# A change to a kernel

A Trainium2 kernel in Tile. Each change is traced through the code before it is run; then its result is given, and at the end why.

## The inputs

From the reference program:

~~~python
kernel_name = 'mk_adj_resnorm_d4_adj_256_c5a1b3'
~~~

The reference program's inputs, by name, type and shape:

~~~text
x: float32 [3327, 256]
adj: float32 [3327, 3327]
L0_gnn_W: float32 [256, 512]
L1_gnn_gcn_w: float32 [256, 256]
L1_gnn_gcn_b: float32 [256]
L1_gnn_ln_g: float32 [256]
L1_gnn_ln_b: float32 [256]
L1_gnn_w_in: float32 [256, 1024]
L1_gnn_conv_w: float32 [512, 4]
L1_gnn_conv_b: float32 [512]
L1_gnn_w_xp: float32 [512, 48]
L1_gnn_w_dt: float32 [16, 512]
L1_gnn_b_dt: float32 [512]
L1_gnn_A_log: float32 [512, 16]
L1_gnn_D_skip: float32 [512]
L1_gnn_w_out: float32 [512, 256]
L2_gnn_W: float32 [256, 256]
L2_gnn_attn_src: float32 [1, 256]
L2_gnn_attn_dst: float32 [1, 256]
L3_gnn_W1: float32 [64, 256]
L3_gnn_W2: float32 [64, 64]
L3_gnn_W3: float32 [64, 256]
L3_gnn_U1: float32 [2, 256, 256]
L3_gnn_U2: float32 [2, 256, 256]
L3_gnn_ln_g: float32 [256]
L3_gnn_ln_b: float32 [256]
~~~

## The kernel

This version passes the check below. Parts that the changes do not touch are left out, as marked.

~~~python
import math
from contextlib import ExitStack, nullcontext
import concourse.bass as bass
import concourse.tile as tile
from concourse import mybir
from concourse.masks import make_identity
from concourse._compat import with_exitstack
F32 = mybir.dt.float32
BF16 = mybir.dt.bfloat16
I32 = mybir.dt.int32
AF = mybir.ActivationFunctionType
ALU = mybir.AluOpType
AX = mybir.AxisListType
PSUM = bass.MemoryType.PSUM
DRAM = bass.MemoryType.DRAM
P = 128
# ... lines 17 to 21 left out
WC = 512
DI = 512
NG = DI // P
DS = 16
# ... lines 26 to 38 left out
def gnn_kernel(ctx: ExitStack, tc: tile.TileContext, n: int, a: dict, out: bass.AP):
# ... lines 40 to 42 left out
    consts = ctx.enter_context(tc.tile_pool(name="consts", bufs=1))
    keep = ctx.enter_context(tc.tile_pool(name="keep", bufs=1))
    small = ctx.enter_context(tc.tile_pool(name="small", bufs=4))
# ... lines 46 to 53 left out
    def load(pool, name):
        t = pool.tile(list(a[name].shape), F32, name=name)
# ... lines 56 to 62 left out
    def rstd_of(dst, var):
        std = small.tile([P, var.shape[1]], F32, name="std")
        nc.scalar.activation(std, var, AF.Sqrt, bias=eps_t)
# ... lines 66 to 70 left out
    def standardize(dst, y, mean, rstd):
        nc.vector.tensor_scalar(dst, y, mean, rstd, op0=ALU.subtract, op1=ALU.mult)
# ... lines 73 to 78 left out
    def transposed(pool, psum, src, name):
        pt = psum.tile([P, D // P, P], F32, name="ps")
# ... lines 81 to 83 left out
        nc.scalar.copy(t, pt)
        return t
    def aggregate(atp, psum, it, rhs, cols, jh=JH, source=None):
# ... lines 87 to 91 left out
            at = atp.tile([P, jh, P], F32, name="at")
# ... lines 93 to 97 left out
    def attend(pool, psum, w, rhs):
        acc = psum.tile([P, D], F32, name="acc")
        for j0 in range(0, nt, 4):
            m = min(4, nt - j0)
            pt = psum.tile([P, 4, P], F32, name="ps")
# ... lines 103 to 105 left out
            nc.scalar.copy(wt[:, :m, :], pt[:, :m, :])
# ... lines 107 to 111 left out
    def projections(wpool, psum):
# ... lines 113 to 116 left out
        for k in range(2):
            pt = psum.tile([DA, P], F32, name="ps")
            nc.tensor.transpose(pt, w1[:, k, :], ident)
            wt = wpool.tile([DA, P], F32, name=f"w1t{k}")
            nc.scalar.copy(wt, pt)
            pw = psum.tile([P, DA], F32, name="ps")
            nc.tensor.matmul(pw, wt, w2, start=True, stop=True)
            for h in range(2):
                nc.scalar.copy(wkq[h][:, k, (1 - h) * DA:(2 - h) * DA], pw)
    with tc.tile_pool(name="l1b", bufs=1) as wpool, tc.tile_pool(name="l1at", bufs=2) as l1at:
        X0 = F[:, :, :D]
        with tc.tile_pool(name="l0", bufs=1) as pool, tc.tile_pool(name="l0w", bufs=2) as work, \
                tc.tile_pool(name="l0at", bufs=4) as atp, \
                tc.tile_pool(name="l0p", bufs=2, space=PSUM) as psum:
            xa = pool.tile([P, nt, D + 1], F32, name="xa")
            nc.vector.memset(xa[:, :, D:], 1.0)
            for it in range(nt):
                if it:
                    acc = aggregate(atp, psum, it, xa, D + 1)
                else:
                    acc = aggregate(atp, psum, it, xa, D + 1, J0, a["x"])
                    w0 = load(pool, "w0")
                xt = work.tile([P, D // P, P], F32, name="xt")
                nc.sync.dma_start(xt, a["xT"][:, :, it * P:(it + 1) * P])
                deg = small.tile([P, 1], F32, name="deg")
                nc.vector.tensor_scalar_add(deg, acc[:, D:D + 1], 1.0)
                nc.vector.reciprocal(rdeg[:, it:it + 1], deg)
                m = work.tile([P, D], F32, name="m")
                nc.vector.tensor_scalar_mul(m, acc[:, :D], rdeg[:, it:it + 1])
                mt = transposed(work, psum, m, "mt")
                po = psum.tile([P, D], F32, name="po")
                for k in range(4):
                    nc.tensor.matmul(po, xt[:, k, :] if k < 2 else mt[:, k - 2, :], w0[:, k, :],
                                     start=(k == 0), stop=(k == 3))
                y = work.tile([P, D], F32, name="y")
                nc.vector.tensor_add(y, po, xa[:, it, :D])
                layernorm(X0[:, it, :], y)
                if it == nt // 2:
                    projections(pool, psum)
# ... lines 156 to 162 stand in the diff
                return tmp.tile([P, NG, 3 + WC], F32, name="t")
            gw = load(wpool, "gcn_w")
            w_dt = wpool.tile([32 * (NG - 1) + DTR, P + D + P], F32, name="w_dt")
            gb, one = w_dt[0:1, P:P + D], w_dt[0:1, P + D:]
            nc.sync.dma_start(gb, bass.AP(tensor=a["gcn_b"].tensor, offset=a["gcn_b"].offset, ap=[[0, 1], [1, D]]))
            nc.vector.memset(one, 1.0)
            def by_channel(name):
                t = wpool.tile([P, D // P], F32, name=name)
                nc.sync.dma_start(t, bass.AP(tensor=a[name].tensor, offset=a[name].offset, ap=[[1, P], [P, D // P]]))
                return t
            g1, b1 = by_channel("ln1_g"), by_channel("ln1_b")
            w_in, conv_w, conv_b, b_dt, d_skip, w_out, A = (
                load(wpool, x) for x in ("w_in", "conv_w", "conv_b", "b_dt", "D_skip", "w_out", "A_log"))
            nc.scalar.activation(A, A, AF.Exp)
            nc.vector.tensor_scalar_mul(A, A, -1.0)
            carry = wpool.tile([P, DS, NG], F32, name="carry")
            nc.vector.memset(carry, 0.0)
            last = wpool.tile([P, NG, 3], F32, name="last")
            nc.vector.memset(last, 0.0)
            w_sp = wpool.tile([P, NG, 32 * (NG - 1) + DTR], F32, name="w_sp")
            nc.vector.memset(w_sp, 0.0)
            for g in range(NG):
                nc.sync.dma_start(w_dt[32 * g:32 * g + DTR, :P], a["w_dt"][:, g * P:(g + 1) * P])
                nc.sync.dma_start(w_sp[:, :, 32 * g:32 * g + DTR], a["w_xp"][:, :, :DTR])
            for k in range(2):
                nc.sync.dma_start(w_sp[:, :, 32 * k + DTR:32 * k + DTR + DS],
                                  a["w_xp"][:, :, DTR + k * DS:DTR + (k + 1) * DS])
            wg = wpool.tile([P, 2, D + 2], F32, name="wg")
            nc.sync.dma_start(wg[:, :, :D], a["gat_w"])
            for k, v in enumerate(("attn_src", "attn_dst")):
                r = scratch()[:, 0, :D]
                nc.sync.dma_start(r, bass.AP(tensor=a[v].tensor, offset=a[v].offset, ap=[[0, P], [1, D]]))
                for i in range(2):
                    scr = scratch()[:, 0, :D]
                    nc.vector.scalar_tensor_tensor(scr, wg[:, i, :D], 1.0, r, op0=ALU.mult, op1=ALU.mult,
                                                   accum_out=wg[:, i, D + k:D + k + 1])
            mhalf = wpool.tile([P, 4], F32, name="mhalf")
            nc.vector.memset(mhalf, -0.5)
            ends = []
            while not ends or ends[-1] < npad:
                prev = ends[-1] if ends else 0
                ends.append(min(npad, prev + min(WC, (len(ends) + 1) * P)))
# ... lines 205 to 210 stand in the diff
            def convolve():
                rest = []
                full = 0
                for it in range(nt):
                    cb = cpsum.tile([P, 2, D], F32, name="cb")
                    acc, tp = cb[:, 0, :], cb[:, 1, :]
                    for j in range(nt):
                        if j % JC == 0:
                            m = min(JC, nt - j)
                            at = l1at.tile([P, JC, P], F32, name="at")
                            nc.sync.dma_start(at[:, :m, :], a["adjT"][it][:, j:j + m, :])
                        nc.tensor.matmul(acc, at[:, j % JC, :], X0[:, j, :], start=(j == 0), stop=(j == nt - 1))
                        if j % JC == JC - 1:
                            if rest:
                                rest.pop(0)()
                            yield full
                    m = cwork.tile([P, D], F32, name="m")
                    nc.scalar.copy(m, acc)
                    if rest:
                        rest.pop(0)()
                    yield full
                    if rest:
                        rest.pop(0)()
                        full += 1
                    for k in range(2):
                        nc.tensor.transpose(tp[:, k * P:(k + 1) * P], m[:, k * P:(k + 1) * P], ident)
                    mt = cwork.tile([P, D], F32, name="m")
                    nc.scalar.copy(mt, tp)
# ... lines 239 to 241 left out
                    h = cwork.tile([P, D], F32, name="hn")
# ... lines 243 to 250 left out
                    def norm(h=h, rs=rs, nb=nb):
                        tc.keep_in_program_order(nc.scalar.activation(h, h, AF.Identity, scale=rs, bias=nb))
                    def turn(it=it, h=h):
                        c = next(x for x in range(nch) if it * P < ends[x])
                        i = it * P - starts[c]
                        if i == 0:
                            hTs[c] = ch.tile([P, D // P, WC], F32, name="hT")
                        pt = psum.tile([P, WC], F32, name="ps")
                        for k in range(2):
                            nc.tensor.transpose(pt[:, k * P:(k + 1) * P], h[:, k * P:(k + 1) * P], ident)
                        for k in range(2):
                            nc.scalar.activation(hTs[c][:, k, i:i + P], pt[:, k * P:(k + 1) * P], AF.Identity,
                                                 scale=g1[:, k:k + 1], bias=b1[:, k:k + 1])
                    rest = [measure, lambda: None, norm, turn]
                    while it == 0 and rest:
                        rest.pop(0)()
# ... lines 267 to 275 left out
            def pump(steps=1, tiles=0):
                nonlocal done
                while steps > 0 or done < min(tiles, nt):
                    t = next(stream, None)
                    if t is None:
                        return values()
                    done, steps = t, steps - 1
            def values():
# ... lines 284 to 288 left out
                pt = psum.tile([P, WC], F32, name="ps")
                for k in range(2):
                    nc.tensor.transpose(pt[:, k * P:(k + 1) * P], X[:, it, k * P:(k + 1) * P], ident)
                xt = cwork.tile([P, D], F32, name="m")
                nc.scalar.copy(xt, pt[:, :D])
                po = psum.tile([P, WC], F32, name="ps")
                for k in range(2):
                    nc.tensor.matmul(po[:, :D + 2], xt[:, k * P:(k + 1) * P], wg[:, k, :], start=(k == 0), stop=(k == 1))
                nc.scalar.copy(col[:, it, :], po[:, D:D + 2])
                g = F[:, it, D:]
                nc.scalar.activation(g, col[:, it, 0:1], AF.Exp, scale=0.2)
                nc.scalar.mul(F[:, it, :D], po[:, :D], g)
            def project(c, g, w):
                ps = psum.tile([P, WC], F32, name="ps")
                for k in range(2):
                    nc.tensor.matmul(ps[:, :w], w_in[:, k, g * P:(g + 1) * P], hTs[c][:, k, :w],
                                     start=(k == 0), stop=(k == 1))
                return ps[:, :w]
            def head(c):
                w = ends[c] - starts[c]
                xc = scratch()
                nc.gpsimd.tensor_copy(xc[:, :, :3], last)
                u = us[c] = ch.tile([P, NG, WC], F32, name="u", bufs=1)[:, :, :w]
                for g in range(NG + 1):
                    if g < NG:
                        nc.scalar.copy(xc[:, g, 3:3 + w], project(c, g, w))
                        nc.scalar.activation(u[:, g, :], xc[:, g, 0:w], AF.Identity, scale=conv_w[:, g, 0:1],
                                             bias=conv_b[:, g:g + 1])
# ... lines 317 to 329 stand in the diff
                                     start=(g == 0), stop=(g == NG - 1))
                left = scratch()[:w_sp.shape[2], 0, :w]
                nc.scalar.copy(left, ps[:w_sp.shape[2], :w])
                bc = rows_of[c] = l1d.tile([2, DS, w], F32, name=f"bc{c}")
                for k in range(2):
                    nc.sync.dma_start(bc[k], left[32 * k + DTR:32 * k + DTR + DS])
                yield None
                v, e = (scratch()[:, :, :w] for _ in range(2))
                for g0 in range(0, NG, 2):
                    pair = [psum.tile([P, WC], F32, name="ps") for _ in range(2)]
                    with tc.high_priority():
                        for g, ps in enumerate(pair, g0):
                            k = slice(32 * g, 32 * g + DTR)
                            nc.tensor.matmul(ps[:, :w], w_dt[k, :P], left[k], start=True, stop=True)
                    for g, ps in enumerate(pair, g0):
# ... lines 345 to 363 stand in the diff
            def gate_input(c, i):
                m = us[c].shape[2] // P
                if i == 0:
                    szs[c] = ch.tile([P, WC // P, DI], F32, name="sz", bufs=1)[:, :m, :]
                ps = psum.tile([P, DI], F32, name="ps")
                for k in range(2):
# ... lines 370 to 410 stand in the diff
                        nc.tensor.matmul(y[:, g * P:(g + 1) * P], h[:, g, i * P:(i + 1) * P], ident, is_transpose=True,
                                         start=(first and g == 0), stop=(last and g == NG - 1))
            def gate(c, ys):
                for i, y in enumerate(ys):
                    nc.vector.tensor_mul(szs[c][:, i, :], y, szs[c][:, i, :])
            def gated(c, i):
                pt = psum.tile([P, NG, P], F32, name="ps")
                for g in range(NG):
                    nc.tensor.transpose(pt[:, g, :], szs[c][:, i, g * P:(g + 1) * P], ident)
                gt = tmp.tile([P, NG, P], F32, name="gt", bufs=1)
                nc.scalar.copy(gt, pt)
                return gt
            def residual(c, i, gt):
                it = starts[c] // P + i
                po = psum.tile([P, WC], F32, name="ps")[:, :D]
                for g in range(NG):
                    nc.tensor.matmul(po, gt[:, g, :], w_out[:, g, :], start=(g == 0), stop=(g == NG - 1))
                nc.vector.tensor_add(X[:, it, :], X0[:, it, :], po)
# ... lines 429 to 438 stand in the diff
                nb = small.tile([P, WC // P], F32, name="nbc")
                nc.gpsimd.tensor_tensor(nb[:, :m], mv[:, :m, 0], rs[:, :m], op=ALU.mult)
                nc.gpsimd.tensor_scalar(nb[:, :m], nb[:, :m], -1.0, None, op0=ALU.mult)
                yield
                for i in range(m):
                    it = starts[c] // P + i
                    x = nc.scalar.activation(X[:, it, :], X[:, it, :], AF.Identity, scale=rs[:, i:i + 1], bias=nb[:, i:i + 1])
                    if i == 0:
                        tc.keep_in_program_order(x)
                nonlocal ready
# ... lines 449 to 509 stand in the diff
                power(rs, mv[:, 1:2])
                nc.gpsimd.tensor_scalar(nb, mv[:, 0:1], rs, -1.0, op0=ALU.mult, op1=ALU.mult)
                nc.scalar.activation(X[:, it, :], X[:, it, :], AF.Identity, scale=rs, bias=nb)
                while valued < ready:
                    values()
                ready = it + 1
            while valued < nt:
                values()
    half = nt // 2 * P
    nseg = npad // SEG
    with tc.tile_pool(name="l3", bufs=1) as pool, tc.tile_pool(name="l3d", bufs=1, space=DRAM) as dram:
        kT = [pool.tile([2 * DA, half], F32, name=f"kT{p}") for p in range(2)]
        qd = [dram.tile([nt, 2 * DA, P], F32, name=f"qd{p}") for p in range(2)]
        mhalf = pool.tile([P, 1], F32, name="mhalf")
        nc.vector.memset(mhalf, -0.5)
        def power(rs, mv):
            nc.gpsimd.tensor_scalar(rs, mv[:, 1:2], EPS, None, op0=ALU.add)
            nc.gpsimd.tensor_tensor(rs, rs, mhalf, op=ALU.pow)
        def key_and_query(work, ps, p, it, xt):
            h, j = divmod(it * P, half)
            for k in range(2):
                nc.tensor.matmul(ps, wkq[h][:, k, :], xt[:, k, :], start=(k == 0), stop=(k == 1))
            key, query = (slice(x * DA, (x + 1) * DA) for x in (h, 1 - h))
            nc.scalar.copy(kT[p][key, j:j + P], ps[key, :])
            q = work.tile([2 * DA, P], F32, name="q")
            nc.scalar.copy(q[query, :], ps[query, :])
            for x in (0, DA):
                nc.sync.dma_start(qd[p][it, x:x + DA, :], q[query, :])
        def layer2_any():
            with tc.tile_pool(name="l2", bufs=1) as pool, tc.tile_pool(name="l2w", bufs=2) as work, \
                    tc.tile_pool(name="l2p", bufs=3, space=PSUM) as psum:
# ... lines 541 to 546 left out
                for it in range(nt):
# ... lines 548 to 551 left out
                    nc.scalar.copy(H[:, it, :], po)
                    for k, v in enumerate((asr, ads)):
# ... lines 554 to 556 left out
                for j0 in range(0, nt, 4):
                    m = min(4, nt - j0)
                    pt = psum.tile([P, 4, P], F32, name="ps")
                    for j in range(m):
                        nc.tensor.transpose(pt[:, j, :], col[:, j0 + j, 0:1].to_broadcast([P, P]), ident)
                    nc.scalar.copy(src[:, j0 * P:(j0 + m) * P], pt[:, :m, :].rearrange("p a b -> p (a b)"))
                for it in range(nt):
# ... lines 564 to 569 left out
                    nc.scalar.activation(sn, src[:, :n], AF.Identity, bias=col[:, it, 1:2])
# ... lines 571 to 575 left out
                    nc.scalar.activation(sn, sn, AF.Exp, bias=neg)
# ... lines 577 to 585 left out
                    nc.scalar.activation(ex, ex, AF.Exp)
                    nc.vector.scalar_tensor_tensor(o, o, 0.0, X[:, it, :], op0=ALU.max, op1=ALU.add)
                    nc.vector.scalar_tensor_tensor(X[:, it, :], ex, -1.0, o, op0=ALU.add, op1=ALU.add)
# ... lines 589 to 594 left out
                    key_and_query(work, psum.tile([P, P], F32, name="ps"), 0, it, xt)
        with tc.tile_pool(name="l2c", bufs=1) as cpool:
            fit = cpool.tile([1, 1], I32, name="fit")
            ats = [cpool.tile([P, min(JH, nt - j0), P], F32, name=f"at{j0}") for j0 in range(0, nt, JH)]
            for k, at in enumerate(ats):
                nc.sync.dma_start(at, a["adjT"][0][:, k * JH:k * JH + at.shape[1], :])
            with tc.tile_pool(name="l2a", bufs=1) as wpool, \
                    tc.tile_pool(name="l2p", bufs=3, space=PSUM) as psum:
# ... lines 603 to 606 left out
                pm = psum.tile([2, P], F32, name="ps")
# ... lines 608 to 612 left out
                ps = psum.tile([1, 1], F32, name="ps")
# ... lines 614 to 618 left out
                nc.scalar.activation(q, col[:, :, 0], AF.Exp, scale=0.8)
                eps = cpool.tile([P, nt], F32, name="eps")
                nc.scalar.activation(eps, col[:, :, 1], AF.Exp, scale=-1.0)
                nc.vector.tensor_scalar_mul(eps, eps, 1e-8)
                r = cpool.tile([P, npad], F32, name="r")
                for j0 in range(0, nt, 4):
                    m = min(4, nt - j0)
                    pt = psum.tile([P, 4, P], F32, name="ps")
                    for j in range(m):
                        nc.tensor.transpose(pt[:, j, :], col[:, j0 + j, 1:2].to_broadcast([P, P]), ident)
                    nc.scalar.activation(r[:, j0 * P:(j0 + m) * P], pt[:, :m, :].rearrange("p a b -> p (a b)"),
                                         AF.Exp, scale=-0.8)
            def layer2():
                with tc.tile_pool(name="l2", bufs=1) as pool, tc.tile_pool(name="l2w", bufs=2) as work, \
                        tc.tile_pool(name="l2at", bufs=4) as atp, \
                        tc.tile_pool(name="l2p", bufs=3, space=PSUM) as psum:
                    def project(it):
                        xt = transposed(work, psum, X[:, it, :], "xt")
                        key_and_query(work, psum.tile([P, P], F32, name="ps"), 0, it, xt)
                    for it in range(nt):
                        acc = psum.tile([P, D + 1], F32, name="acc")
                        for j0 in range(0, nt, JH):
                            m = min(JH, nt - j0)
                            if it:
                                at = atp.tile([P, JH, P], F32, name="at")
# ... lines 644 to 647 left out
                            nc.vector.tensor_tensor(
                                w[:, :m, :], r[:, None, it * P:(it + 1) * P].to_broadcast([P, m, P]),
                                q[:, j0:j0 + m, None].to_broadcast([P, m, P]), op=ALU.max)
# ... lines 651 to 662 left out
                        nc.scalar.activation(ex, ex, AF.Exp)
                        o = work.tile([P, D], F32, name="o")
                        nc.scalar.activation(o, acc[:, :D], AF.Relu, scale=den)
                        nc.vector.scalar_tensor_tensor(o, ex, -1.0, o, op0=ALU.add, op1=ALU.add)
# ... lines 667 to 671 left out
                        nc.gpsimd.tensor_scalar(X[:, it, :], o, mv[:, 0:1], rs, op0=ALU.subtract, op1=ALU.mult)
# ... lines 673 to 681 left out
        for k, x in enumerate((-0.5, -1.0, 0.3, 1.5)):
# ... lines 683 to 689 left out
        if npad > n:
            nc.vector.reduce_sum(valid, ident[:, P - (npad - n):], axis=AX.X)
            nc.vector.tensor_scalar(valid, valid, -1.0, 1.0, op0=ALU.mult, op1=ALU.add)
# ... lines 693 to 697 left out
        here = tc.keep_in_program_order
        def in_order(op):
            return lambda *x, **k: tc.keep_in_program_order(op(*x, **k))
        def scores(work, psum, p, q, e):
            copy = in_order(nc.scalar.copy) if p else nc.scalar.copy
# ... lines 703 to 705 left out
            for c0 in range(0, half, KC):
                pl = psum.tile([P, 2, 512], F32, name="sc", bufs=1)
                ws = [min(KC, n - c0 - h * half) for h in range(2)]
                with tc.high_priority() if not p else nullcontext():
                    for h, w in enumerate(ws):
# ... lines 711 to 716 left out
                if ws[0] == ws[1]:
                    copy(halves[:, :, c0:c0 + ws[0]], pl[:, :, :ws[0]])
                else:
                    for h, w in enumerate(ws):
                        copy(halves[:, h, c0:c0 + w], pl[:, h, :w])
                yield
        def aggregated(atp, psum, it, rhs, each=J3):
# ... lines 724 to 726 left out
                at = atp.tile([P, J3, P], F32, name="at")
# ... lines 728 to 734 left out
        def diffused(work, atp, psum, p, it, out, each=J3):
# ... lines 736 to 738 left out
            if p:
                s = work.tile([P, D], F32, name="s")
                nc.sync.dma_start(s, sd[it])
                nc.gpsimd.tensor_tensor(t, t, s, op=ALU.add)
# ... lines 743 to 746 left out
            nc.vector.scalar_tensor_tensor(d, acc, rd, t, op0=ALU.mult, op1=ALU.add)
            out.append(d)
        def attended(work, psum, e, rhs, tp=2, copy=nc.scalar.copy):
            acc = psum.tile([P, D], F32, name="acc")
            for j0 in range(0, nt, 4):
# ... lines 752 to 756 left out
                copy(wt[:, :m, :], pt[:, :m, :])
# ... lines 758 to 762 left out
        def last_of(steps):
            *_, x = steps
# ... lines 765 to 779 left out
        def crossing(work, v, top, base, lim, add=ALU.add, reached=ALU.is_ge):
            k = top.shape[1]
            cs = work.tile([P, k], F32, name="cs", bufs=1)
            nc.vector.tensor_tensor_scan(cs, ones[:, :k], top, initial=base, op0=ALU.mult, op1=add)
# ... lines 784 to 793 left out
        def search_short(work, sm, e, total, v, kept):
# ... lines 795 to 799 left out
            nc.scalar.activation(e, e, AF.Exp, bias=neg, accum_out=total)
            nc.scalar.activation(top, top, AF.Exp, bias=neg)
# ... lines 802 to 806 left out
        def search_long(work, sm, e, total, v, kept, halves=False):
# ... lines 808 to 814 left out
            here(nc.scalar.activation(junk, e, AF.Exp, bias=neg[:, 0:1], scale=0.5, accum_out=root))
            yield
            here(nc.scalar.activation(e, e, AF.Exp, bias=neg[:, 1:2], accum_out=total))
# ... lines 818 to 827 left out
            here(nc.scalar.activation(junk, e, AF.Relu, bias=nc1, accum_out=f1))
            yield
            here(nc.scalar.activation(junk, e, AF.Sign, bias=c1, scale=-1.0, accum_out=sg))
            yield
            nc.vector.tensor_scalar(k1, sg, -0.5, npad / 2, op0=ALU.mult, op1=ALU.add)
            nc.vector.scalar_tensor_tensor(m1, k1, c1, f1, op0=ALU.mult, op1=ALU.add)
            rc, na = t("rc"), t("na")
            nc.vector.reciprocal(rc, c1)
            nc.vector.tensor_scalar(na, m1, lim, rc, op0=ALU.add, op1=ALU.mult)
            den, nu, p, q = t("den"), t("nu"), t("p"), t("q")
            nc.vector.tensor_scalar(den, k1, 0.5, UNDER, op0=ALU.mult, op1=ALU.add)
            nc.vector.reciprocal(den, den)
            nc.vector.tensor_scalar(nu, na, UNDER, den, op0=ALU.add, op1=ALU.mult)
            nc.vector.tensor_scalar(p, nu, 0.0, 1.0, op0=ALU.max, op1=ALU.add)
# ... lines 842 to 848 left out
            nc.gpsimd.tensor_tensor(big, k1, na, op=ALU.subtract)
            nc.gpsimd.tensor_scalar(big, big, 32.0, HUGE, op0=ALU.is_lt, op1=ALU.mult)
            s, dm, ends, same = t("s"), t("dm"), t1(sm, "ends", 2), t("same")
            nc.gpsimd.tensor_tensor(s, c2, c1, op=ALU.subtract)
            nc.gpsimd.tensor_scalar(same, s, 0.0, None, op0=ALU.is_equal)
            nc.gpsimd.tensor_tensor(s, s, same, op=ALU.add)
            nc.gpsimd.tensor_scalar(ends, factors[:, 2:], k1, 1.0, op0=ALU.mult, op1=ALU.max)
            yield
            here(nc.scalar.activation(junk, e, AF.Relu, bias=nc2, accum_out=f2))
            yield
            here(nc.scalar.activation(junk, e, AF.Sign, bias=c2, scale=-1.0, accum_out=sg))
            yield
            nc.vector.tensor_scalar(k2, sg, -0.5, npad / 2, op0=ALU.mult, op1=ALU.add)
            nc.vector.scalar_tensor_tensor(m2, k2, c2, f2, op0=ALU.mult, op1=ALU.add)
# ... lines 863 to 865 left out
            nc.vector.tensor_scalar(s, s, ends[:, 0:1], ends[:, 1:2], op0=ALU.max, op1=ALU.min)
            nc.vector.reciprocal(s, s)
            c3 = t("c3")
            nc.vector.scalar_tensor_tensor(c3, c2, UNDER, m2, op0=ALU.mult, op1=ALU.add)
            nc.vector.tensor_scalar(c3, c3, lim, s, op0=ALU.add, op1=ALU.mult)
            nc.vector.scalar_tensor_tensor(c3, c3, c2, big, op0=ALU.add, op1=ALU.max)
            rest, base = t("rest"), t("base")
            cand = candidates(work)
            for h, r in enumerate((rest, base)):
# ... lines 875 to 882 left out
            nc.gpsimd.tensor_scalar(base, base, rest, total, op0=ALU.add, op1=ALU.subtract)
# ... lines 884 to 886 left out
            cs = crossing(work, v, top, base, lim, ALU.subtract, ALU.is_le)
# ... lines 888 to 893 left out
            nc.vector.tensor_scalar(upper, upper, v, 0.0, op0=ALU.is_equal, op1=ALU.add, accum_out=r[:, :1])
            nc.vector.tensor_sub(r[:, :1], r[:, 1:], r[:, :1])
            drops = sm.tile([P, 2, 8], F32, name="drop")
            nc.vector.tensor_tensor(drops, count[:, None, :].to_broadcast([P, 2, 8]),
                                    r[:, :, None].to_broadcast([P, 2, 8]), op=ALU.is_ge)
            nc.vector.tensor_scalar(drops, drops, -HUGE, v, op0=ALU.mult, op1=ALU.add)
            sums = t1(sm, "sums", 2)
            for i, c in enumerate((0, half)):
                drop = drops[:, i, :]
                part = e[:, c:c + half]
                with tc.issue_after(bound[0].ins):
# ... lines 905 to 919 left out
        def first(work, psum, it, acc, f, xf):
# ... lines 921 to 924 left out
            for i, v in enumerate((xf, xa)):
# ... lines 926 to 932 left out
            for k in range(4):
                mm = nc.tensor.matmul(ps[:, 0, :], xt[:, k, :], (u1 if k < 2 else u2)[:, 0, k % 2, :],
                                      start=(k == 0), stop=(k == 3))
                if k == 0:
                    tc.keep_in_program_order(mm)
# ... lines 938 to 944 left out
            nc.scalar.copy(Y[:, it, :], ps[:, 1, :])
            nc.scalar.copy(G[:, it, :], pg[:, 0, :])
            key_and_query(work, pg[:, 1, :P], 1, it, xt[:, 2:, :])
            yield
        def second(work, psum, it, acc, f, xf):
            h = work.tile([P, D], F32, name="h")
            nc.vector.scalar_tensor_tensor(h, acc, f, xf, op0=ALU.mult, op1=ALU.add)
            xb = work.tile([P, D], F32, name="t")
            nc.gpsimd.tensor_tensor(xb, X[:, it, :], b3, op=ALU.add)
# ... lines 954 to 958 left out
            nc.gpsimd.tensor_scalar(h, h, mv[:, 0:1], rs, op0=ALU.subtract, op1=ALU.mult)
            nc.gpsimd.tensor_tensor(h, h, g3, op=ALU.mult)
            nc.gpsimd.tensor_tensor(h, h, xb, op=ALU.add)
# ... lines 962 to 969 left out
            here(nc.scalar.activation(h, h, AF.Identity, scale=rs, bias=nb))
# ... lines 971 to 973 left out
        def unresolved(sm, psum, p):
# ... lines 975 to 977 left out
            nc.vector.scalar_tensor_tensor(a, tot, -TOP_P, kept, op0=ALU.mult, op1=ALU.add)
            nc.vector.scalar_tensor_tensor(f1, tot, tol, a, op0=ALU.mult, op1=ALU.add)
            nc.vector.tensor_scalar(f1, f1, 0.0, None, op0=ALU.is_ge)
            nc.vector.tensor_sub(a, a, v)
            nc.vector.scalar_tensor_tensor(f2, tot, -tol, a, op0=ALU.mult, op1=ALU.add)
            nc.vector.scalar_tensor_tensor(f1, f2, 0.0, f1, op0=ALU.is_lt, op1=ALU.mult)
            nc.vector.tensor_scalar(f1, f1, -1.0, 1.0, op0=ALU.mult, op1=ALU.add)
# ... lines 985 to 991 left out
        def both(*parts):
            parts = list(parts)
            while parts:
                parts = [x for x in parts if next(x, parts) is not parts]
        with tc.tile_pool(name="l3w", bufs=2) as work, tc.tile_pool(name="l3s", bufs=4) as sm, \
                tc.tile_pool(name="l3at", bufs=3) as atp:
# ... lines 998 to 1004 left out
            with tc.tile_pool(name="l3p", bufs=2, space=PSUM) as psum:
                es, searches, xfs, todo = {}, {}, [], None
                for i in range(-1, nt):
                    parts = []
                    if i + 1 < nt:
                        parts.append(start(0, i + 1, es, searches, search_short))
                    more = range(len(xfs), min(nt, i + DL + 1))
                    for j in more[:1]:
                        parts.append(diffused(work, atp, psum, 0, j, xfs))
                    both(*parts)
                    if todo is not None:
                        next(todo)
                    if i + 1 < nt:
                        next(searches[i + 1])
                    for j in more[1:]:
                        both(diffused(work, atp, psum, 0, j, xfs))
                    if i >= 0:
                        f = normalizer(sm, kepts[0][:, i:i + 1], tots[0][:, i:i + 1])
                        values = attended(work, psum, es[i], X)
                        next(values)
                        if todo is not None:
                            next(todo)
                        todo = first(work, psum, i, last_of(values), f, xfs[i])
                        next(todo)
                both(todo)
                fl0 = unresolved(sm, psum, 0)
            with tc.tile_pool(name="l3q", bufs=3, space=PSUM) as psum:
                es, searches, xfs = {}, {}, []
                result = iter(())
                for i in range(-2, nt + 1):
                    def search(t):
                        if 0 <= t < nt:
                            next(searches[t])
                    values, logits, spread = iter(()), iter(()), iter(())
                    if 0 < i:
                        values = attended(work, psum, es[i - 1], G, 3, in_order(nc.scalar.copy))
# ... lines 1041 to 1044 left out
                    def slot(products, looks, pair=False):
                        if pair:
                            next(logits, None)
                        for _ in range(products * len(more)):
                            next(spread, None)
                        if pair:
                            next(logits, None)
                        next(values, None)
# ... lines 1053 to 1055 left out
                    next(result, None)
# ... lines 1057 to 1059 left out
                    next(logits, None)
                    next(result, None)
                    for _ in range(3 * len(more)):
                        next(spread, None)
                    next(logits, None)
                    search(i + 2)
                    next(values, None)
                    search(i)
                    next(result, None)
                    slot(3, i + 1, True)
                    slot(3, i + 1, True)
                    for _ in result:
# ... lines 1072 to 1081 left out
                    if 0 < i:
                        f = normalizer(sm, kepts[1][:, i - 1:i], tots[1][:, i - 1:i])
                        result = second(work, psum, i - 1, next(values), f, xfs[i - 1])
# ... lines 1085 to 1091 left out
        def top_p(work, sm, pw, e, total):
# ... lines 1093 to 1098 left out
            for step in (8, 4, 2, 1):
# ... lines 1100 to 1102 left out
                nc.vector.scalar_tensor_tensor(c, d, lo, c, op0=ALU.add, op1=ALU.mult)
# ... lines 1104 to 1106 left out
            for k in range(23):
                over()
                nc.vector.tensor_scalar(d, mass, lim, 0.5 if k < 22 else 1.0, op0=ALU.is_ge, op1=ALU.subtract)
                nc.vector.scalar_tensor_tensor(c, d, bits[:, k:k + 1], c, op0=ALU.mult, op1=ALU.add)
# ... lines 1111 to 1114 left out
            nc.vector.tensor_scalar(ties, ties, d, 1.0, op0=ALU.mult, op1=ALU.add)
            nc.vector.tensor_scalar(junk, e, c, None, op0=ALU.is_equal)
            r = work.tile([P, n], F32, name="rank", bufs=1)
            nc.vector.tensor_tensor_scan(r, junk, junk, initial=0.0, op0=ALU.add, op1=ALU.max)
# ... lines 1119 to 1123 left out
        def again(p, it):
            with tc.tile_pool(name="l3w", bufs=2) as work, tc.tile_pool(name="l3s", bufs=1) as sm, \
                    tc.tile_pool(name="l3at", bufs=2) as atp, tc.tile_pool(name="l3p", bufs=2, space=PSUM) as psum:
# ... lines 1127 to 1135 left out
                nc.vector.tensor_scalar(neg, m8[:, 0:1], -1.0, math.log(1.5), op0=ALU.mult, op1=ALU.add)
                nc.scalar.activation(e, e, AF.Exp, bias=neg, accum_out=total)
# ... lines 1138 to 1141 left out
                both((second if p else first)(work, psum, it, acc, f, xfs[0]))
# ... lines 1143 to 1149 left out
def kernel(**inputs):
# ... lines 1151 to 1154 left out
    n = i["x"].shape[0]
    nt = -(-n // P)
    npad = nt * P
    def rows(w):
        return w.reshape(w.shape[0] // P, P, *w.shape[1:]).swapaxes(0, 1)
    x = np.pad(i["x"], ((0, npad - n), (0, 0)))
    adj = np.pad(i["adj"], ((0, npad - n), (0, npad - n)))
    u = {k: np.stack([rows(m.T) for m in i[f"L3_gnn_{k}"]], 1) for k in ("U1", "U2")}
    arrays = {
        "x": rows(x),
        "xT": rows(x.T),
        "adj": adj[:, :n],
        "adjT": adj.reshape(nt, P, nt, P).transpose(0, 3, 2, 1),
        "w0": rows(i["L0_gnn_W"].T),
        "gcn_w": rows(i["L1_gnn_gcn_w"]),
# ... lines 1170 to 1172 left out
        "w_in": rows(i["L1_gnn_w_in"]),
        "conv_w": rows(i["L1_gnn_conv_w"]),
        "conv_b": rows(i["L1_gnn_conv_b"]),
        "w_xp": rows(i["L1_gnn_w_xp"]),
        "w_dt": i["L1_gnn_w_dt"],
        "b_dt": rows(i["L1_gnn_b_dt"]),
        "A_log": rows(i["L1_gnn_A_log"]),
        "D_skip": rows(i["L1_gnn_D_skip"]),
        "w_out": rows(i["L1_gnn_w_out"]),
        "gat_w": rows(i["L2_gnn_W"].T),
        "attn_src": i["L2_gnn_attn_src"],
        "attn_dst": i["L2_gnn_attn_dst"],
        "W1": rows(i["L3_gnn_W1"].T),
        "W2": i["L3_gnn_W2"].T,
        "W3": rows(i["L3_gnn_W3"].T),
# ... lines 1188 to 1194 left out
    aps = {
        k: nc.dram_tensor(f"in_{k}", v.shape, mybir.dt.from_np(v.dtype), kind="ExternalInput").ap()
# ... lines 1197 to 1203 left out
~~~

## The check

Each version is built for the chip and then run in the instruction-level simulator with its race detector on. The run must end, and the outputs must be finite and agree with the reference within bounds. A version can fail by a data race, a semaphore race, a deadlock, NaN or inf, wrong values, a read of memory that it has not written, or a refusal by the build. The simulator fills memory that was never written with NaN and refuses most reads of bytes that still belong to an earlier tile. Tile gives a tile its slot at its first write; tiles of one tag take their slots in the order in which the code first writes them, while other ready work may be reordered; a deadlock over slots is found when the kernel is built. The race detector takes semaphore waits and drains, with what follows from them, as order. Queue order serves between TensorE's matmuls and transposes, except in the row-tile case below; on another engine it does not order a compute instruction's write after an earlier compute instruction's read, whatever the distance. It also counts as data races, when nothing orders them, two engines on one PSUM bank and 32-partition quadrant, reads included; two matmuls from different row tiles of one tiling mode into one bank and quadrant; and two Pool instructions in which different Q7 cores both read or both write the same 16 partitions, the cores being counted from each operand's start partition. A wait on an engine's compute instruction covers its earlier compute instructions. Most reads of SBUF or PSUM bytes last written under another tensor's name are refused, padding included.

## Change 1, to the kernel above

~~~diff
--- before.py
+++ after.py
@@ -156,7 +156,8 @@
         with tc.tile_pool(name="l1aw", bufs=1) as cwork, tc.tile_pool(name="l1c", bufs=2) as ch, \
                 tc.tile_pool(name="l1t", bufs=3) as tmp, tc.tile_pool(name="l1s", bufs=2) as work, \
                 tc.tile_pool(name="l1y", bufs=1, space=PSUM) as ypsum, \
-                tc.tile_pool(name="l1p", bufs=3, space=PSUM) as psum, \
+                tc.tile_pool(name="l1p", bufs=1, space=PSUM) as psum, \
+                tc.tile_pool(name="l1a", bufs=2, space=PSUM) as apsum, \
                 tc.tile_pool(name="l1d", bufs=1, space=DRAM) as l1d, \
                 tc.tile_pool(name="l1q", bufs=1, space=PSUM) as cpsum:
             def scratch():
@@ -205,6 +206,11 @@
             nch = len(ends)
             starts = [0] + ends[:-1]
             hTs, us, szs, rows_of = {}, {}, {}, {}
+            pin = lambda x: x
+            chain = []
+            def chained(op, *x, **k):
+                with tc.issue_after(chain[-1].ins) if chain else nullcontext():
+                    chain.append(op(*x, **k))
             def power(rs, var):
                 nc.gpsimd.tensor_scalar(rs, var, EPS, None, op0=ALU.add)
                 nc.gpsimd.tensor_tensor(rs, rs, mhalf[:, :var.shape[1]], op=ALU.pow)
@@ -317,13 +323,14 @@
                     if g:
                         ug = u[:, g - 1, :]
                         for k in range(1, 4):
-                            nc.vector.scalar_tensor_tensor(ug, xc[:, g - 1, k:k + w], conv_w[:, g - 1, k:k + 1], ug,
-                                                           op0=ALU.mult, op1=ALU.add)
+                            (nc.vector.scalar_tensor_tensor(ug, xc[:, g - 1, k:k + w], conv_w[:, g - 1, k:k + 1],
+                                                               ug, op0=ALU.mult, op1=ALU.add))
                     if g < NG:
                         yield None
                 nc.gpsimd.tensor_copy(last, xc[:, :, w:w + 3])
                 yield None
-                nc.scalar.activation(u, u, AF.Silu)
+                for g in range(NG):
+                    nc.scalar.activation(u[:, g, :], u[:, g, :], AF.Silu)
                 ps = psum.tile([P, WC], F32, name="ps")
                 for g in range(NG):
                     nc.tensor.matmul(ps[:w_sp.shape[2], :w], w_sp[:, g, :], u[:, g, :],
@@ -345,19 +352,21 @@
                         nc.scalar.activation(v[:, g, :], ps[:, :w], AF.Identity, bias=b_dt[:, g:g + 1])
                         nc.scalar.activation(e[:, g, :], ps[:, :w], AF.Abs, bias=b_dt[:, g:g + 1])
                     yield None
-                nc.scalar.activation(e, e, AF.Exp, scale=-1.0)
                 e1 = scratch()[:, :, :w]
-                nc.scalar.activation(e1, e, AF.Identity, bias=1.0)
+                for g in range(NG):
+                    nc.scalar.activation(e[:, g, :], e[:, g, :], AF.Exp, scale=-1.0)
+                    nc.scalar.activation(e1[:, g, :], e[:, g, :], AF.Identity, bias=1.0)
                 yield None
-                nc.vector.scalar_tensor_tensor(e, e1, 1.0, e, op0=ALU.subtract, op1=ALU.subtract)
+                (nc.vector.scalar_tensor_tensor(e, e1, 1.0, e, op0=ALU.subtract, op1=ALU.subtract))
                 yield None
-                nc.scalar.activation(e1, e1, AF.Ln)
+                for g in range(NG):
+                    nc.scalar.activation(e1[:, g, :], e1[:, g, :], AF.Ln)
                 yield None
-                nc.vector.tensor_sub(e1, e1, e)
-                dt = ch.tile([P, NG, WC], F32, name="dt", bufs=1)[:, :, :w]
-                nc.vector.scalar_tensor_tensor(dt, v, 0.0, e1, op0=ALU.max, op1=ALU.add)
-                du = by_group(ch.tile([P, NG * (1 + WC)], F32, name="du", bufs=1), w)
-                nc.vector.tensor_mul(du[:, :, 1:], dt, u)
+                (nc.vector.tensor_sub(e1, e1, e))
+                dt = ch.tile([P, NG, WC], F32, name="dt", bufs=2)[:, :, :w]
+                (nc.vector.scalar_tensor_tensor(dt, v, 0.0, e1, op0=ALU.max, op1=ALU.add))
+                du = ch.tile([P, NG, WC], F32, name="du", bufs=1)[:, :, :w]
+                (nc.vector.tensor_mul(du, dt, u))
                 for g in range(NG):
                     nc.scalar.mul(u[:, g, :], u[:, g, :], d_skip[:, g:g + 1])
                 yield c, dt, du
@@ -370,41 +379,37 @@
                     nc.tensor.matmul(ps, hTs[c][:, k, i * P:(i + 1) * P], w_in[:, k, DI:],
                                      start=(k == 0), stop=(k == 1))
                 nc.scalar.copy(szs[c][:, i, :], ps)
-            dAs, dbs = ([cwork.tile([P, NG * (1 + WC)], F32, name=f"{x}{i}") for i in range(m)]
-                        for x, m in (("dA", 2), ("db", 3)))
-            def by_group(t, w):
-                return t[:, :NG * (1 + w)].rearrange("p (g w) -> p g w", g=NG)
-            lines = [cwork.tile([P, 2, 1 + WC], F32, name=f"row{i}") for i in range(3)]
-            for r in lines:
-                nc.vector.memset(r[:, 0, 0:1], 1.0)
-            def row(c, s):
+            hs, prods = ([cwork.tile([P, NG, WC], F32, name=f"{x}{i}") for i in range(2)] for x in ("h", "hc"))
+            lines = [cwork.tile([P, 2, WC], F32, name=f"row{i}") for i in range(3)]
+            def row(k):
+                c, s = states[k]
                 w = us[c].shape[2]
-                r = lines[(c * DS + s) % 3][:, :, :1 + w]
-                nc.sync.dma_start(r[:, :, 1:], rows_of[c][None, :, s, :].to_broadcast([P, 2, w]))
+                r = lines[k % 3][:, :, :w]
+                nc.sync.dma_start(r, rows_of[c][None, :, s, :].to_broadcast([P, 2, w]))
                 return r
-            def decay(x, s):
-                c, dt, du = x
+            def decay(k, g):
+                c, dt, _ = xs[states[k][0]]
                 w = dt.shape[2]
-                dA = by_group(dAs[s % 2], w)
-                if s < 2 and (c == 0 or w != ends[c - 1] - starts[c - 1]):
-                    nc.gpsimd.memset(dA[:, :, 0:1], 0.0)
-                for g in range(NG):
-                    nc.scalar.activation(dA[:, g, 1:], dt[:, g, :], AF.Exp, scale=A[:, g, s:s + 1])
-                nc.scalar.copy(du[:, :, 0], carry[:, s, :])
-            def feed(x, s, B):
-                du = x[2]
-                w = du.shape[2] - 1
-                tc.keep_in_program_order(nc.vector.tensor_mul(
-                    by_group(dbs[(x[0] * DS + s) % 3], w), du, B[:, 0:1, :].to_broadcast([P, NG, 1 + w])))
-            def scan(x, s):
-                w = x[1].shape[2]
-                h = dbs[(x[0] * DS + s) % 3]
-                m = NG * (1 + w)
-                nc.vector.tensor_tensor_scan(h[:, :m], dAs[s % 2][:, :m], h[:, :m],
-                                             initial=0.0, op0=ALU.mult, op1=ALU.add)
-                h = by_group(h, w)
-                nc.scalar.copy(carry[:, s, :], h[:, :, w])
-                return h[:, :, 1:]
+                dA = apsum.tile([P, WC], F32, name="dA")[:, :w]
+                with tc.issue_after(decays[-1].ins) if decays else nullcontext():
+                    decays.append(nc.scalar.activation(dA, dt[:, g, :], AF.Exp,
+                                                       scale=A[:, g, states[k][1]:states[k][1] + 1]))
+                return dA
+            def feed(k):
+                du = xs[states[k][0]][2]
+                w = du.shape[2]
+                nc.gpsimd.tensor_tensor(hs[k % 2][:, :, :w], du, rows[k][:, 0:1, :].to_broadcast([P, NG, w]), op=ALU.mult)
+            def scan(k, g, dA):
+                c, s = states[k]
+                h = hs[k % 2][:, g, :dA.shape[1]]
+                chained(nc.vector.tensor_tensor_scan, h, dA, h, initial=carry[:, s, g:g + 1] if c else 0.0,
+                        op0=ALU.mult, op1=ALU.add)
+            def product(k):
+                h, r = hs[k % 2], rows.pop(k)
+                w = r.shape[2]
+                g = prods[k % 2][:, :, :w]
+                chained(nc.vector.tensor_mul, g, h[:, :, :w], r[:, 1:2, :].to_broadcast([P, NG, w]))
+                return g
             def add_up(ys, h, first=False, last=False):
                 for i, y in enumerate(ys):
                     for g in range(NG):
@@ -429,10 +434,8 @@
             def back(c):
                 m = szs[c].shape[1]
                 mv = small.tile([P, WC // P, 2], F32, name="mvc")
-                ahead = gated(c, 0)
                 for i in range(m):
-                    gt, ahead = ahead, gated(c, i + 1) if i + 1 < m else None
-                    residual(c, i, gt)
+                    residual(c, i, gated(c, i))
                     stats(mv[:, i, :], X[:, starts[c] // P + i, :])
                 rs = small.tile([P, WC // P], F32, name="rsc")
                 power(rs[:, :m], mv[:, :m, 1])
@@ -449,61 +452,59 @@
                 ready = ends[c] // P
                 yield
             pump(tiles=ends[0] // P)
-            x = None
+            xs, decays = {}, []
             for i, x in enumerate(head(0)):
                 if i % 2:
                     pump()
+            xs[0] = x
             states = [(c, s) for c in range(nch) for s in range(DS)]
-            rows = [row(*states[0]), row(*states[1])]
-            decay(x, 0)
-            feed(x, 0, rows[0])
+            rows = {k: row(k) for k in range(2)}
+            for k in range(2):
+                feed(k)
+            dAs = [decay(0, g) for g in range(2)]
             ys = ahead = None
-            for c in range(nch):
+            for k, (c, s) in enumerate(states):
                 w = us[c].shape[2]
-                for s in range(DS):
-                    if s + 1 < DS:
-                        nxt = (x, s + 1)
-                    else:
-                        nxt = (y, 0) if c + 1 < nch else None
-                    k = c * DS + s + 2
-                    if k < len(states):
-                        rows.append(row(*states[k]))
-                    if nxt:
-                        decay(*nxt)
-                    h = scan(x, s)
-                    if s == 0 and c:
+                if k + 2 < len(states):
+                    rows[k + 2] = row(k + 2)
+                for g in range(NG):
+                    scan(k, g, dAs.pop(0))
+                    if g < 2:
+                        dAs.append(decay(k, g + 2))
+                    elif k + 1 < len(states):
+                        dAs.append(decay(k + 1, g - 2))
+                with tc.high_priority():
+                    nc.scalar.copy(carry[:, s, :], hs[k % 2][:, :, w - 1])
+                if DS - 13 <= s < DS - 1 and c + 1 < nch:
+                    if s == DS - 13:
+                        pump(steps=0, tiles=ends[c + 1] // P)
+                        ahead = head(c + 1)
+                    xs[c + 1] = next(ahead)
+                h = product(k)
+                if k + 2 < len(states):
+                    feed(k + 2)
+                if s == 0:
+                    if c:
                         gate(c - 1, ys)
-                    if nxt:
-                        feed(*nxt, rows[1])
-                    nc.vector.tensor_mul(h, h, rows.pop(0)[:, 1:2, 1:].to_broadcast([P, NG, w]))
-                    if s == 0:
-                        ys = [ypsum.tile([P, DI], F32, name=f"y{i}") for i in range(w // P)]
-                        add_up(ys, us[c], first=True)
-                    add_up(ys, h, last=(s == DS - 1))
-                    if s == 0 and c:
-                        tail = back(c - 1)
-                    if s in (0, 4) and c:
-                        next(tail)
-                    if 2 <= s < 2 + w // P:
-                        gate_input(c, s - 2)
-                    if s == 8:
-                        nc.scalar.activation(szs[c], szs[c], AF.Silu)
-                    if c or s % 4 < 3:
-                        pump()
-                    if DS - 13 <= s < DS - 1 and c + 1 < nch:
-                        if s == DS - 13:
-                            pump(steps=0, tiles=ends[c + 1] // P)
-                            ahead = head(c + 1)
-                        y = next(ahead)
-                if c + 1 < nch:
-                    x = y
+                    ys = [ypsum.tile([P, DI], F32, name=f"y{i}") for i in range(w // P)]
+                    add_up(ys, us[c], first=True)
+                add_up(ys, h, last=(s == DS - 1))
+                if s == 0 and c:
+                    tail = back(c - 1)
+                if s in (0, 4) and c:
+                    next(tail)
+                if 2 <= s < 2 + w // P:
+                    gate_input(c, s - 2)
+                if s == 8:
+                    for i in range(w // P):
+                        nc.scalar.activation(szs[c][:, i, :], szs[c][:, i, :], AF.Silu)
+                if c or s % 4 < 3:
+                    pump()
             gate(nch - 1, ys)
             m = us[nch - 1].shape[2] // P
-            ahead = gated(nch - 1, 0)
             for i in range(m):
                 it = starts[nch - 1] // P + i
-                gt, ahead = ahead, gated(nch - 1, i + 1) if i + 1 < m else None
-                residual(nch - 1, i, gt)
+                residual(nch - 1, i, gated(nch - 1, i))
                 mv = small.tile([P, 2], F32, name="mv")
                 stats(mv, X[:, it, :])
                 rs, nb = (small.tile([P, 1], F32, name=x) for x in ("rs", "nb"))
~~~

### Trace

1. The hunks, in order.
 - Pools: `l1p` goes from `bufs=3` to 1; a new PSUM pool `l1a` has `bufs=2`.
 - Helpers: `pin` (no use in the printed lines) and `chained`, which puts each op behind the last with `issue_after`.
 - `head`: Silu, Exp, Identity and Ln split by group; `dt` gets `bufs=2`; `du` loses its leading column.
 - Recurrence: `dA0/1`, `db0..2` and the 513-wide rows go; `h0/1`, `hc0/1` and 512-wide rows come. `dA` moves to PSUM, `feed` to GpSimd, and the scan runs per group with `initial=carry`.
 - `back` and the tail: `gated` no longer runs one ahead.
 - Main loop: a flat `k` over `states`, with `feed(k + 2)`, `decay` two groups ahead, and `head(c + 1)` stepped before the product.

2. PSUM banks. The kernel name gives n = 256, so nt = 2 and `ends` = [128, 256]: nch = 2, w = 128. In general `y0..y3` take 4 banks, `ps` 1, `dA` 2 (512 fp32 = 2048 bytes each), and `cb` ([P, 2, 256] fp32) 1. The total is 8, as before with 4 + 3 + 1. It fits.

3. SBUF per partition. Gone: 2 × 8208 + 3 × 8208 for dA and db, 3 × 4104 for the rows, 8208 for `du`: 61,560 bytes. New: 4 × 8192 for h and hc, 3 × 4096 for the rows, 8192 for `du`, 8192 for the second `dt`: 61,440. No growth.

4. Can one `ps` slot deadlock? `pair = [psum.tile(...) for _ in range(2)]` writes both tiles before either is read in code order. The second matmul needs the slot of the first. That slot is freed by the two activations into `v` and `e`, which depend on the first matmul, on `b_dt`, and on slots of tag "t". The fourth "t" tile of this head, `e`, takes the slot of `xc`, whose readers all stand earlier. No printed edge makes those activations wait for the second matmul, and ready work may pass a matmul that waits for a slot. So matmul 0, two reads, matmul 1, two reads: no cycle.
 The old `gated(i + 1)` before `residual(i)` with `gt` at `bufs=1` was another such inversion; the change removes it.

5. Other users of `ps`: `project` is copied out at once, and so are the `w_sp` matmuls of `head`, into `left`. `values` writes `pt`, copies it to `xt`, then writes `po`. `gated` copies `pt` to `gt` before `residual` writes `po`. `gate_input` copies out at once, and `turn` reads `pt` before any other tile. Each release depends only on earlier work. The body of `measure` is left out.

6. The `dA` slots. `dAs` starts with (0,0),(0,1). At k=0: scan g=0 pops (0,0), then decay (0,2) is issued; g=1 pops (0,1), then (0,3); g=2 pops (0,2), then (1,0); g=3 pops (0,3), then (1,1). Each third write needs the slot whose scan has already been traced. At k=31 nothing is appended for g=2,3 and the list empties exactly. The chain of `decays` on ScalarE follows that same order, so it cannot oppose the slots.

7. Does the DVE chain oppose anything? Its order is scan 0..3 of k, product k, scan 0 of k+1. Product k needs the row DMA and `prods[k % 2]` free of `add_up(k-2)`, both traced earlier. `gate(c - 1, ys)` is outside the chain. All edges point forward.
 A second question: may the NoSync edge from product k to scan (k,3) stand in for the real RAW on `h`? `issue_after` is described as adding an edge; the data dependency is tracked separately from the tile's accesses. No line shows one replacing the other, but this is the place where a same-engine RAW rests on it.

8. Is the scan legal? `tensor_tensor_scan, h, dA, h, initial=carry[:, s, g:g + 1]`: the Trainium skill's PSUM page allows at most one tensor input from PSUM for a VectorE instruction and does not count pointer scalars. Here `dA` is in PSUM, `h` in SBUF, and the [P,1] carry in SBUF starts at partition 0 like `h`. `crossing` already passes `initial=base`. ScalarE writes one `dA` bank in fp32 while VectorE reads the other, so the two streams share no bank.

9. Is the math the same? Before, a leading column with dA = 0 and du = carry times a 1.0 in the row injected the carry between groups. Now each group starts from its own `initial`. For c = 0 it is 0.0, matching the zeroed carry. For c = 1, state s reads `carry[:, s, g]`, written by `nc.scalar.copy(carry[:, s, :], hs[k % 2][:, :, w - 1])` at k-16. The last column is w-1 = 127 now that the leading column is gone. The copy precedes `feed(k + 2)`, which overwrites that buffer, and the product goes to `prods`, so `h` is intact.

10. Buffer lives. `feed(k + 2)` writes `hs[k % 2]` after scan, copy and product of k in the trace. `row(k + 2)` writes `lines[(k + 2) % 3]`, last used by product k-1. `prods[k % 2]` is rewritten at k+2, after `add_up(k)`. Tile sees every one of these accesses.
 `feed` on GpSimd touches SBUF only, and all its operands start at partition 0, so each Q7 core keeps its own partitions.

11. The chunk hand-over. `head` yields: 4 in the group loop, 1 after `last`, 1 after `bc`, 2 for the pairs, 1 after Identity, 1 after the subtraction, 1 after Ln, and the tuple: 12. The loop calls `next(ahead)` for s = 3..14: 12. So `xs[1]` is the tuple at s=14, k=14. `row(16)` stands before it, but needs only `us[1]` (s=3) and `rows_of[1]` (s=8). `feed(16)` stands after it. `decay(16, 0)` comes at k=15.

12. Does `du` with `bufs=1` block? The new `du` is written at s=14. The old one's last reader is `feed(15)`, traced at k=13. `dt` of chunk 0 is read until `decay(15, 3)` at k=15, beyond the new `dt` at s=14, and that has two slots. `u` of chunk 1 is first written at s=3; `us[0]` was last read by `add_up` at s=0.

13. The split activations. `e1 = scratch()` is now named earlier, but its first write still follows `e`; its slot is that of `left`, already read by the matmuls and DMAs. Group by group, Exp precedes Identity on the same slice, and the subtraction reads both whole. The values are unchanged. `u` is multiplied into `du` before the `d_skip` scaling.

14. Gate and tail. At c=1, s=0: `gate(0, ys)`, new `ys`, `add_up`, then `back(0)` up to its first yield; `gate_input(1, 0)` at s=2 rewrites `sz` after `gated` has read it. `sz` is Silu'd per tile at s=8, all of it for w // P = 1.
 Partial reads: `hs`, `prods` and rows are read only in `:w`, which is written first. No printed line still uses `by_group` or `dbs`.

15. Weighing. Space, slot order, counts, operands and carries close. The riskiest new access is the PSUM `dA`, read by the scan while ScalarE runs ahead; it closes by `name="dA"` in a two-slot pool and the pop order in step 6. What remains open is how `issue_after` combines with the RAW of step 7, and the unseen `measure`. The forecast is that the version passes.

Verdict before the run: it passes the check (chance of passing: 84 in 100).

### Result

The version passed the check.

## Why change 1 passed

A near version deadlocked:

~~~text
DeadlockException: Deadlock detected!
Tile ps_3468 (needed by I-3469, InstMatmult from kernel.py::432) is waiting for a slot of tag 'ps' (without tag= or offset=, a tile's tag is its name) of pool 'l1p' (bufs=1); all of that tag's slots are held by ps_3461.
Tile gt_3466 (needed by I-3467, InstTensorCopy from kernel.py::426) is waiting for a slot of tag 'gt' (without tag= or offset=, a tile's tag is its name) of pool 'l1t' (bufs=1); all of that tag's slots are held by gt_3459.
[cut]
~~~

From that version to this one:

~~~diff
--- before.py
+++ after.py
@@ -435,8 +435,6 @@
                 m = szs[c].shape[1]
                 mv = small.tile([P, WC // P, 2], F32, name="mvc")
-                ahead = gated(c, 0)
                 for i in range(m):
-                    gt, ahead = ahead, gated(c, i + 1) if i + 1 < m else None
-                    residual(c, i, gt)
+                    residual(c, i, gated(c, i))
                     stats(mv[:, i, :], X[:, starts[c] // P + i, :])
                 rs = small.tile([P, WC // P], F32, name="rsc")
@@ -505,9 +503,7 @@
             gate(nch - 1, ys)
             m = us[nch - 1].shape[2] // P
-            ahead = gated(nch - 1, 0)
             for i in range(m):
                 it = starts[nch - 1] // P + i
-                gt, ahead = ahead, gated(nch - 1, i + 1) if i + 1 < m else None
-                residual(nch - 1, i, gt)
+                residual(nch - 1, i, gated(nch - 1, i))
                 mv = small.tile([P, 2], F32, name="mv")
                 stats(mv, X[:, it, :])
~~~

The pass holds because each `ps` tile can be emptied without waiting for the next one. The change cuts `l1p` to one slot, and `gt` already had `bufs=1`. The closest break was `gated` running one tile ahead of `residual`; `residual(c, i, gated(c, i))` and its twin in the tail now drain `pt` into `gt`, then run `po`, then free `gt`.

The near version shows the cycle. `gated(c, i + 1)` wrote its `pt` before `residual(c, i, gt)`. Its copy (the waiting `InstTensorCopy`) needed the `gt` slot, held until `residual` had read the earlier `gt`. `residual`'s matmul (`I-3469`) needed the `ps` slot, held by that `pt` (`ps_3461`). Counting from the near diff's hunk headers, 432 and 426 are `nc.tensor.matmul(po, ...)` and `nc.scalar.copy(gt, pt)`. The message does not say whether `back` or the tail called them.

The rule is Tile's: tiles of one tag take slots in the code's order of first writes, and a cycle is found at build. It comes from the check's text, and the message fits it. In the kernel before the change `gated` ran ahead too; likely the three `ps` slots in `l1p` protected it, since `po` could take a free one.

On a chip. No chip run of this version is shown, and a pass in the simulator leaves that open.

The trace in hindsight. The forecast was right. Step 4 decided it, by naming the old `gated(i + 1)` before `residual(i)` as an inversion that the change removes, and step 5 closed the new order.

Step 2 is false: "The kernel name gives n = 256, so nt = 2". With `ends` = [128, 256] every m is 1, `gated(c, i + 1)` is never called and the near version could not have met this cycle. The message needs m of at least 2, so n exceeds 256; the inputs give it: `x` is [3327, 256], so n = 3327. Step 14's "for w // P = 1" falls with it for the chunk concerned. Steps 6 and 11 to 12 walked two chunks on that guess.

The pass settles, for this checker, step 7's doubt about `issue_after` and step 5's unseen `measure`.

To carry over. When a change cuts a PSUM pool to one slot, look for every place where a helper writes a second tile of that tag before the first one's consumer runs, above all run-ahead code that also holds another one-slot tag. Take loop counts from the shapes, not from a kernel's name.
